# A change to a kernel

A Trainium2 kernel in raw Bass. Each change is traced through the code before it is run; then its result is given, and at the end why.

## The inputs

From the reference program:

~~~python
kernel_name = 'mk_gnn_preln_d4_gnn_r8_4fb028'
~~~

The reference program's inputs, by name, type and shape:

~~~text
x: float32 [6250, 256]
src: int32 [106250]
dst: int32 [106250]
edge_type_8: int32 [106250]
L0_gnn_W: float32 [256, 512]
L0_gnn_b: float32 [256]
L1_gnn_W_rel: float32 [8, 256, 256]
L1_gnn_W_root: float32 [256, 256]
L1_gnn_bias: float32 [256]
L1_gnn_ln_gamma: float32 [256]
L1_gnn_ln_beta: float32 [256]
L2_gnn_W: float32 [4, 256, 64]
L2_gnn_att: float32 [4, 128]
L3_gnn_W_pre: float32 [256, 256]
L3_gnn_b_pre: float32 [256]
L3_gnn_alpha_pre: float32 [256]
L3_gnn_W_mp: float32 [256, 256]
L3_gnn_b_mp: float32 [256]
L3_gnn_alpha_mp: float32 [256]
L3_gnn_W_post: float32 [256, 256]
L3_gnn_b_post: float32 [256]
~~~

## The kernel

This version passes the check below. Parts that the changes do not touch are left out, as marked.

~~~python
import concourse.bass as bass
from concourse import mybir
from contextlib import ExitStack
FP32 = mybir.dt.float32
BF16 = mybir.dt.bfloat16
I32 = mybir.dt.int32
ALU = mybir.AluOpType
ACT = mybir.ActivationFunctionType
AX = mybir.AxisListType
N, D, E = 6250, 256, 106250
R, H, F = 8, 4, 64
P = 128
NT = 50
NP = NT * P
RT = 49
LAST = N - (RT - 1) * P
CH = -(-E // P)
EP = CH * P
CG = -(-CH // P)
FULLP = E // CH
REST = E - FULLP * CH
U = 18
# ... lines 23 to 33 stand in the diff
LT = 24
OOB = 60000.0
BIG = 1.0e30
EPS = 1e-5
def wait(eng, sem, value):
    if isinstance(value, int) and value <= 0:
        return
    eng.wait_ge(sem, value)
class Chain:
    def __init__(self, eng, sem, base=0):
        self.eng, self.sem, self.base, self.n = eng, sem, base, 0
    def __call__(self, ins):
        self.n += 1
        ins.then_inc(self.sem, 1)
        self.eng.wait_ge(self.sem, self.base + self.n)
def build(nc, A, out):
    top = ExitStack()
    with top:
        def dram(name, shape, dt=FP32):
            return nc.dram_tensor(name, shape, dt).ap()
        dst_d = dram("dst_d", (CH, P))
        src_d = dram("src_d", (CH, P))
        rel_d = dram("rel_d", (CH, P))
        wgt_d = dram("wgt_d", (CH, P))
# ... lines 58 to 65 stand in the diff
        z_t = dram("z_t", (NP, H * (F + 1) + H))
        m_t = dram("m_t", (NP, D))
        def sb(name, shape, dt=FP32, ctx=top):
            return ctx.enter_context(nc.sbuf_tensor(name, shape, dt))
        X = sb("X", [P, NT, D])
        Hh = sb("Hh", [P, NT, D])
        ident = sb("ident", [P, P])
        iota = sb("iota", [P, P])
# ... lines 74 to 79 left out
        node = sb("node", [P, NT])
        last_dst = sb("last_dst", [P, NT], I32)
        stats = sb("stats", [P, NT, 6])
        rstd, nmr = sb("rstd", [P, NT]), sb("nmr", [P, NT])
        till_2 = top.enter_context(ExitStack())
        look_tile = sb("look_tile", [1, RT * LT], I32, ctx=till_2)
        ed_sb = sb("ed_sb", [P, NT * (H + 1)], ctx=till_2)
        till_1 = till_2.enter_context(ExitStack())
        item_rel = sb("item_rel", [P, IG * P], I32, ctx=till_1)
        item_wgt = sb("item_wgt", [P, IG * P], ctx=till_1)
        item_chunk = sb("item_chunk", [P, IG], I32, ctx=till_1)
        env = dict(locals())
# ... lines 92 to 98 stand in the diff
            layer1_sums(env)
        till_1.close()
        item_links(env)
        with Sums(env, "b2", WZ):
# ... lines 103 to 105 left out
        with Sums(env, "b3"):
            layer3_tables(env)
            layer3_sums(env)
class Phase:
# ... lines 110 to 117 left out
    def sb(self, name, shape, dt=FP32):
        return self.ctx.enter_context(self.nc.sbuf_tensor(f"{self.name}_{name}", shape, dt))
    def ps(self, name, shape, dt=FP32):
        return self.ctx.enter_context(self.nc.psum_tensor(f"{self.name}_{name}", shape, dt))
    def sem(self, name):
        self.sems.append(self.nc.alloc_semaphore(f"{self.name}_{name}"))
        return self.sems[-1]
def setup(env):
    nc, A = env["nc"], env["A"]
    X, ident, iota = env["X"], env["ident"], env["iota"]
    with Phase(nc, "su") as ph:
        di = ph.sb("di", [P, CH], I32)
# ... lines 130 to 139 left out
        num = ph.sb("num", [P, NT])
# ... lines 141 to 157 left out
        dls, xl, cst, fill = ph.sem("edges_in"), ph.sem("x_in"), ph.sem("const"), ph.sem("filled")
        dv, cs, bs, its, itt, itc = (ph.sem(n) for n in ("dve", "counts", "bounds", "items", "itemsT", "itemsTc"))
        fst, put, back, pl, rdy = (ph.sem(n) for n in ("floats", "put", "back", "pool", "item_put"))
        ranks, placed = ph.sem("ranks"), ph.sem("placed")
        with nc.Block() as block:
            @block.gpsimd
            def _(pool):
                chain = Chain(pool, pl)
                chain(pool.memset(ident[:, :], 0.0))
                chain(pool.affine_select(out=ident[:, :], in_=ident[:, :], compare_op=ALU.not_equal, fill=1.0,
                                         base=0, pattern=[[-1, P]], channel_multiplier=1))
                pool.iota(iota[:, :], pattern=[[1, P]], base=0, channel_multiplier=0,
                          allow_small_or_imprecise_dtypes=True).then_inc(cst, 1)
                pool.iota(ii[:, :], pattern=[[P, IG]], base=0, channel_multiplier=1,
                          allow_small_or_imprecise_dtypes=True).then_inc(cst, 1)
                pool.memset(ones[:, :], 1.0).then_inc(cst, 1)
                pool.memset(env["eps_c"][:, :], EPS).then_inc(cst, 1)
                pool.memset(X[:, RT - 1:NT, :], 0.0).then_inc(cst, 1)
                pool.wait_ge(cst, 5)
            @block.sync
            def _(sp):
                sp.wait_ge(fill, 3)
                full = FULLP * CH
                for t, name in ((di, "dst"), (si, "src"), (ti, "edge_type_8")):
                    sp.dma_start(t[0:FULLP, :], A[name][0:full].rearrange("(p f) -> p f", f=CH)).then_inc(dls, 16)
                    sp.dma_start(t[FULLP:FULLP + 1, 0:REST], A[name][full:E].rearrange("(a f) -> a f", a=1))\
                        .then_inc(dls, 16)
                sp.wait_ge(cst, 5)
                for c in range(0, RT - 1, 12):
                    sp.dma_start(X[:, c:c + 12, :], A["x"][c * P:(c + 12) * P, :].rearrange("(t p) d -> p t d", p=P))\
                        .then_inc(xl, 16)
                sp.dma_start(X[0:LAST, RT - 1, :], A["x"][(RT - 1) * P:N, :]).then_inc(xl, 16)
                for c in range(0, WR, D):
                    sp.dma_start(env["z_t"][RT * P:NP, c:min(c + D, WR)], X[:, RT, 0:min(D, WR - c)])\
                        .then_inc(put, 16)
                sp.wait_ge(fst, 1)
# ... lines 194 to 209 stand in the diff
                chain = Chain(v, dv)
                v.memset(di[:, :], int(PADDST)).then_inc(fill, 1)
                v.memset(si[:, :], 0).then_inc(fill, 1)
                v.memset(ti[:, :], 0).then_inc(fill, 1)
                v.wait_ge(fill, 3)
                v.wait_ge(dls, 16 * 6)
                chain(v.tensor_copy(df[:, :], di[:, :]))
# ... lines 217 to 220 left out
                v.scalar_tensor_tensor(out=rl[:, :], in0=sf[:, :], scalar=float(R), in1=tf[:, :],
                                       op0=ALU.mult, op1=ALU.add).then_inc(fst, 1)
                v.wait_ge(fst, 1)
                v.wait_ge(pl, 2)
                v.wait_ge(cst, 5)
# ... lines 226 to 229 left out
                v.sem_inc(cs, 1)
# ... lines 231 to 307 left out
    big = env["Hh"][:, :, :].rearrange("p t d -> p (t d)")
# ... lines 309 to 329 left out
    ld, fl = b["shifted_in"], b["filled"]
    with nc.Block() as block:
        @block.sync
        def _(sp):
            sp.wait_ge(fl, 2)
            row = lambda a: a.rearrange("(a f) -> a f", a=1)
            sp.dma_start(cur, dst.rearrange("(p f) -> p f", f=w)).then_inc(ld, 16)
            sp.dma_start(prv[0:1, 1:w], row(dst[0:w - 1])).then_inc(ld, 16)
            sp.dma_start(prv[1:P, :], dst[w - 1:n - 1].rearrange("(p f) -> p f", f=w)).then_inc(ld, 16)
            sp.dma_start(nxt[0:P - 1, :], dst[1:n - w + 1].rearrange("(p f) -> p f", f=w)).then_inc(ld, 16)
            sp.dma_start(nxt[P - 1:P, 0:w - 1], row(dst[n - w + 1:n])).then_inc(ld, 16)
            sp.wait_ge(ld, 80)
        @block.vector
        def _(v):
            chain = Chain(v, b["dve"])
            v.memset(prv, -1.0).then_inc(fl, 1)
            v.memset(nxt, -1.0).then_inc(fl, 1)
            v.wait_ge(ld, 80)
            chain(v.tensor_tensor(b["nst"][:, :], cur, prv, ALU.is_equal))
            chain(v.tensor_tensor(b["nen"][:, :], cur, nxt, ALU.is_equal))
            chain(v.tensor_scalar(b["en"][:, :], b["nen"][:, :], -1.0, 1.0, ALU.mult, ALU.add))
            b["n"] = chain.n
# ... lines 352 to 355 left out
        tf, eq, wsum, sf = b["x3"], b["x4"], b["x5"], b["x6"]
        loaded, put, fin = ph.sem("loaded"), ph.sem("put"), ph.sem("weights")
# ... lines 358 to 377 left out
            def _(pe):
                for _ in range(2 * R // H):
                    seg_carry(pe, b, H)
            @block.sync
            def _(sp):
                sp.dma_start(tf, scan_view(env["rel_d"])).then_inc(loaded, 16)
                sp.dma_start(sf, scan_view(env["src_d"])).then_inc(loaded, 16)
                sp.wait_ge(fin, 1)
                sp.dma_start(scan_view(env["wgt_d"]), eq).then_inc(put, 16)
                sp.wait_ge(put, 16)
# ... lines 388 to 393 left out
    lo = 0 if k % 2 else 1
# ... lines 395 to 437 left out
def items(env):
    nc = env["nc"]
    with Phase(nc, "it") as ph:
        cf, tl, ci = ph.sb("cf", [P, IG]), ph.sb("tl", [P, IG]), env["item_chunk"]
        rows, low = ph.sb("rows", [P, IG, 4, P]), ph.sb("low", [P, IG, P], BF16)
        pt = ph.ps("pt", [P, 4, P])
        got, idx, gat, dv, tr, cp, rd, put, put2 = (ph.sem(n) for n in (
            "got", "idx", "gathered", "dve", "tr", "cp", "rd", "put_global", "put_local"))
        with nc.Block() as block:
# ... lines 447 to 462 left out
            def _(pool):
                pool.wait_ge(idx, 1)
                for g in range(IG):
                    for k, d in enumerate(("dst_d", "src_d", "rel_d", "wgt_d")):
                        pool.indirect_dma_start(out=rows[:, g, k, :], out_offset=None, in_=env[d][:, :],
                                                in_offset=bass.IndirectOffsetOnAxis(ap=ci[:, g:g + 1], axis=0))\
                            .then_inc(gat, 16)
                pool.wait_ge(gat, 16 * 4 * IG)
            @block.vector
            def _(v):
                chain = Chain(v, dv)
                v.wait_ge(got, 32)
                v.tensor_copy(ci[:, :], cf[:, :]).then_inc(idx, 1)
                chain(v.tensor_scalar(tl[:, :], tl[:, :], float(P), None, ALU.mult))
                v.wait_ge(gat, 16 * 4 * IG)
                v.wait_ge(put, 32)
                for g in range(IG):
# ... lines 480 to 482 left out
                    v.sem_inc(rd, 1)
                    v.wait_ge(tr, g + 1)
# ... lines 485 to 487 left out
                    chain(v.tensor_copy(env["item_rel"][:, s], pt[:, 2, :]))
                    v.tensor_copy(env["item_wgt"][:, s], pt[:, 3, :]).then_inc(cp, 1)
                v.wait_ge(cp, IG)
            @block.tensor
            def _(pe):
                for g in range(IG):
                    pe.wait_ge(rd, g + 1)
                    wait(pe, cp, g)
# ... lines 496 to 654 stand in the diff
        self.var, self.mean, self.dif, self.std = (ph.sb(n, [P, NT]) for n in ("var", "mean", "dif", "std"))
        self.summed, self.rooted, self.link, self.ready = (
            ph.sem(n) for n in ("var_ready", "root_ready", "scales_link", "scales_ready"))
    def dve(self, v):
        s, c = self.env["stats"], Chain(v, self.link)
# ... lines 660 to 665 left out
        v.scalar_tensor_tensor(out=self.var[:, :], in0=self.var[:, :], scalar=1.0 / D, in1=self.dif[:, :],
                               op0=ALU.mult, op1=ALU.add).then_inc(self.summed, 1)
        v.wait_ge(self.rooted, 1)
        c(v.reciprocal(rstd[:, :], self.std[:, :]))
        c(v.scalar_tensor_tensor(out=nmr[:, :], in0=self.mean[:, :], scalar=-0.5, in1=rstd[:, :],
                                 op0=ALU.mult, op1=ALU.mult))
        v.sem_inc(self.ready, 1)
    def act(self, act):
        act.wait_ge(self.summed, 1)
        act.activation(self.std[:, :], self.var[:, :], ACT.Sqrt, bias=self.env["eps_c"][:, 0:1])\
            .then_inc(self.rooted, 1)
        act.wait_ge(self.ready, 1)
# ... lines 678 to 709 stand in the diff
    return ap.rearrange("p k q -> p (k q)")
def load_rows(sp, sem, pairs):
    for t, a in pairs:
# ... lines 713 to 721 left out
class Dense:
    def __init__(self, env, name, width, kt=2, un=2):
        self.env, self.nc, self.kt, self.width, self.un = env, env["nc"], kt, width, un
        self.ph = ph = Phase(env["nc"], name)
# ... lines 726 to 729 left out
        self.rows_ready, self.transposed, self.copied, self.products, self.taken, self.mid_done, self.link = (
            ph.sem(n) for n in ("rows_ready", "transposed", "copied", "products", "taken", "mid_done", "link"))
    def turns(self, engine, step):
        un, n = self.un, NT // self.un
        def body(j, last=False):
# ... lines 735 to 741 left out
        ident = self.env["ident"]
        def transpose(a):
            pe.wait_ge(self.rows_ready, a.t + 1)
            wait(pe, self.copied, a.t - 1)
            for k in range(self.kt):
                last = pe.transpose(self.psT[a.u][:, k, :], self.rows[:, a.u, k, :], ident[:, :])
            last.then_inc(self.transposed, 1)
# ... lines 749 to 782 left out
    def dve(self, v, pre, post, npre, npost, end=None, nend=0):
# ... lines 784 to 796 left out
        def step(a, left):
            base = 2 * npre if a.first else n * a.t + 2 * npre - nend
            if left == 2:
                do_pre(Tile(self.un, a.j, a.k + 2), base)
                base = base + npre
            if not left:
                base = base - npre
# ... lines 804 to 814 left out
GL = 5
def tile_stores(d, sp, parts):
# ... lines 817 to 821 left out
                sp.dma_start(target(t), slots[:, u, :]).then_inc(sems[u], 16)
    for _, sems, _ in parts:
        for s in sems:
# ... lines 825 to 831 stand in the diff
        wT = ph.sb("wT", [P, 4, D])
        bias = ph.sb("bias", [P, D])
        nring = ph.sb("nring", [P, 2 * GL], I32)
        ag = ph.sb("ag", [P, 2 * GL, D])
        res = ph.sb("res", [P, 2, D])
        pw = ph.ps("pw", [P, 4, P])
        ld, wt, wc, nr, go = (ph.sem(n) for n in ("loaded", "w_transposed", "w_copied", "ring", "go"))
        turn = ph.sem("turn")
        sc = Scales(env, ph)
        gs = [ph.sem(f"gathered{i}") for i in range(2 * GL)]
        with nc.Block() as block:
            @block.sync
            def _(sp):
                for a in range(2):
                    sp.dma_start(wn[:, a, :, :], A["L0_gnn_W"][a * P:(a + 1) * P, :].rearrange("p (k q) -> p k q", q=P))\
                        .then_inc(ld, 16)
                load_rows(sp, ld, [(bias[:, :], A["L0_gnn_b"])])
            @block.vector
            def _(v):
# ... lines 851 to 859 left out
                def post(a, c):
# ... lines 861 to 863 left out
                    v.sem_inc(turn, 1)
                    return v.bn_stats(tile_of(env["stats"], t), tile_of(X, t))
# ... lines 866 to 869 left out
            def _(pe):
                pe.wait_ge(ld, 48)
                for a in range(2):
                    wait(pe, wc, a)
                    for k in range(4):
                        last = pe.transpose(pw[:, k, :], wn[:, a, k, :], env["ident"][:, :])
                    last.then_inc(wt, 1)
                pe.wait_ge(wc, 2)
                d.pe(pe, lambda k: wT[:, k, :])
            @block.scalar
            def _(act):
                d.act(act)
# ... lines 882 to 902 stand in the diff
def layer1_tables(env):
    nc, A = env["nc"], env["A"]
    q = R // 2
    with Phase(nc, "t1") as ph:
        w = env["Hh"][:, 0:2 * R, :].rearrange("p (k t) d -> p k (t d)", k=2)
# ... lines 908 to 912 left out
        ld, ready, trn, cpy = ph.sem("loaded"), ph.sem("rows_ready"), ph.sem("transposed"), ph.sem("copied")
        began, lb = ph.sem("sums_begun"), ph.sem("bias_in")
        mm = [ph.sem(f"products{i}") for i in range(2)]
        out = [ph.sem(f"out{i}") for i in range(2)]
        st = [ph.sem(f"stored{i}") for i in range(2)]
        view = env["rel_t"].rearrange("(n r) d -> n (r d)", r=R)
        with nc.Block() as block:
            @block.sync
            def _(sp):
                load_rows(sp, lb, [(bias[:, :], A["L1_gnn_bias"])])
                for r in range(R):
                    sp.dma_start(w[:, :, r * D:(r + 1) * D],
                                 A["L1_gnn_W_rel"][r, :, :].rearrange("(k p) o -> p k o", p=P)).then_inc(ld, 16)
# ... lines 926 to 932 left out
            def _(pool):
                pool.wait_ge(lb, 16)
                pool.tensor_copy(env["sums"][:, :, :], bias[:, :].unsqueeze(1).to_broadcast([P, NT, D]))\
                    .then_inc(began, 1)
                pool.wait_ge(began, 1)
            @block.vector
            def _(v):
                def body(t):
                    v.wait_ge(mm[0], t + 1)
                    wait(v, st[0], 16 * t)
                    v.tensor_copy(o[:, 0, :], psO[0][:, :]).then_inc(out[0], 1)
                body(0)
                with v.Fori(1, NT) as t:
                    body(t)
# ... lines 947 to 949 left out
                def transpose(t, u):
                    pe.wait_ge(ready, t + 1)
                    wait(pe, cpy, t - 1)
                    for k in range(2):
                        last = pe.transpose(psT[u][:, k * P:(k + 1) * P], rows[:, u, k, :], env["ident"][:, :])
                    last.then_inc(trn, 1)
# ... lines 956 to 1007 left out
HS = H * U
NG = ITEMS // U
NA = 4
# ... lines 1011 to 1016 left out
        filled, loaded, dv, rdy, put = (ph.sem(n) for n in ("filled", "loaded", "link", "ready", "put"))
        src = env["item_gdst_d"]
        full = (IG - 1) * P
# ... lines 1020 to 1060 left out
def attention(env):
    nc, sums = env["nc"], env["sums"]
    W = 3 * H
# ... lines 1064 to 1077 left out
        fd, fe, one = ph.sb("fd", [1, H]), ph.sb("fe", [1, H]), ph.sb("one", [1, P])
# ... lines 1079 to 1082 left out
        ps = [ph.ps(f"ps{i}", [P, 512]) for i in range(NA)]
        pd, pe_t, px, pm = (ph.ps(n, [P, 512]) for n in ("pd", "pe_t", "px", "pm"))
        ed = pd[:, 0:U * W].rearrange("p (k q h) -> p k h q", q=3, h=H)
        tots = pm[0:1, 0:4 * HS].rearrange("p (q h s) -> p q h s", q=4, h=H)
        back, facs = pm[0:HS, 4 * HS:4 * HS + 2], pm[:, 4 * HS + 4:4 * HS + 4 + H]
        const, past, go, staged, cols, link, selected, looked, scored, turned, ev_in = (ph.sem(n) for n in (
            "const", "past", "go", "staged", "columns", "link", "selected", "looked_up", "scored", "scores_turned",
            "scores_in"))
# ... lines 1091 to 1096 left out
        gs = [ph.sem(f"gathered{i}") for i in range(2)]
# ... lines 1098 to 1385 left out
class Sums:
    def __init__(self, env, name, width=D):
        self.env, self.name, self.width, self.ctx = env, name, width, ExitStack()
    def __enter__(self):
        self.env["sums"] = self.ctx.enter_context(
            self.env["nc"].sbuf_tensor(f"{self.name}_sums", [P, NT, self.width], FP32))
        return self
    def __exit__(self, *a):
        self.ctx.close()
NS = 6
NB = 3
# ... lines 1397 to 1401 left out
    def __init__(self, env, ph, table, idx, weighted, G=None):
        self.env, self.nc, self.table, self.idx, self.weighted = env, env["nc"], table, idx, weighted
# ... lines 1404 to 1407 left out
        self.ps = [ph.ps(f"ps{i}", [P, D]) for i in range(NS)]
        self.staged, self.go, self.built, self.products, self.added = (
            ph.sem(n) for n in ("staged", "go", "selections", "products", "added"))
        self.gs = [ph.sem(f"gathered{k}") for k in range(U)]
# ... lines 1412 to 1444 left out
            v.tensor_scalar(self.S[:, k % NS, :], self.env["iota"][:, :], self.r_dst[:, c:c + 1],
                            self.r_wgt[:, c:c + 1], ALU.is_equal, ALU.mult).then_inc(self.built, 1)
        else:
            v.tensor_scalar(self.S[:, k % NS, :], self.env["iota"][:, :], self.r_dst[:, c:c + 1], None,
                            ALU.is_equal).then_inc(self.built, 1)
# ... lines 1450 to 1452 left out
        to = tile_of(self.env["sums"], tile)
# ... lines 1454 to 1461 left out
def layer1_sums(env):
    nc, A, X, sums = env["nc"], env["A"], env["X"], env["sums"]
    W = D + 2 * H
# ... lines 1465 to 1470 left out
        cv, gl, y = ph.sb("cv", [P, D]), ph.sb("gl", [P, D]), ph.sb("y", [P, D])
# ... lines 1472 to 1476 left out
        ld, wr, ones, link, turn = (ph.sem(n) for n in ("loaded", "weights", "ones", "link", "turn"))
        normed1, turned1, copied1, root, conv, gelu, updated = (ph.sem(n) for n in (
            "rows_normed", "rows_turned", "rows_copied", "root_products", "conv", "gelu", "x_updated"))
# ... lines 1480 to 1482 left out
        st = [ph.sem(f"stored{i}") for i in range(NB)]
# ... lines 1484 to 1486 left out
            def _(pool):
                m.groups(pool, lambda g, n: m.gather(pool, g, n))
# ... lines 1489 to 1644 left out
                def transpose(rows, ps, sem):
                    for k in range(2):
                        last = pe.transpose(ps[:, k * P:(k + 1) * P], rows[:, k * P:(k + 1) * P], ident[:, :])
                    last.then_inc(sem, 1)
# ... lines 1649 to 1688 left out
    nc, A, X, Hh, sums = env["nc"], env["A"], env["X"], env["Hh"], env["sums"]
    with Phase(nc, "a3") as ph:
        m = Turns(env, ph, env["m_t"], env["item_src"], False)
        w, b, one = ph.sb("w", [P, 2, D]), ph.sb("b", [1, D]), ph.sb("one", [1, P])
# ... lines 1693 to 1695 left out
        ld, ones, link = ph.sem("loaded"), ph.sem("ones"), ph.sem("link")
        rows, turned, copied, product, out = (ph.sem(n) for n in (
            "rows_ready", "rows_turned", "rows_copied", "products_out", "out_ready"))
        st, tail = [ph.sem(f"stored{i}") for i in range(NB)], [ph.sem(f"stored_last{i}") for i in range(NB)]
        with nc.Block() as block:
            @block.gpsimd
            def _(pool):
                m.groups(pool, lambda g, n: m.gather(pool, g, n))
# ... lines 1704 to 1805 left out
    nc, X = env["nc"], env["X"]
    with Phase(nc, "aa") as ph:
        den, rec, o = ph.sb("den", [P, GL, H]), ph.sb("rec", [P, GL, H]), ph.sb("o", [P, GL, D])
        link, turn, fin = ph.sem("link"), ph.sem("turn"), ph.sem("stats_in")
        sc = Scales(env, ph)
# ... lines 1811 to 1828 left out
                        v.bn_stats(tile_of(env["stats"], GL * n + k), tile_of(X, GL * n + k)).then_inc(fin, 1)
# ... lines 1830 to 1832 left out
            def _(act):
                sc.act(act)
# ... lines 1835 to 1838 left out
    nc, A, X, Hh = env["nc"], env["A"], env["X"], env["Hh"]
# ... lines 1840 to 1844 left out
        ld = ph.sem("loaded")
        with nc.Block() as block:
            @block.sync
            def _(sp):
                sp.dma_start(w[:, :, :], A["L3_gnn_W_pre"].rearrange("(k p) o -> p k o", p=P)).then_inc(ld, 16)
                load_rows(sp, ld, [(bias[:, :], A["L3_gnn_b_pre"]), (alpha[:, :], A["L3_gnn_alpha_pre"])])
            @block.vector
            def _(v):
                v.wait_ge(ld, 48)
                def post(a, c):
                    t, u, h = a.t, a.u, a.h
                    c(v.tensor_tensor(x[:, u, :], d.psO[u][:, :], bias[:, :], ALU.add))
                    return prelu(v, c, tile_of(Hh, t), x[:, u, :], alpha[:, :], tmp[:, u, :])
                d.dve(v, None, post, 0, 2)
            @block.tensor
            def _(pe):
                pe.wait_ge(ld, 48)
                d.pe(pe, lambda k: w[:, k, :])
            @block.scalar
            def _(act):
                d.act(act, pre=lambda a: normed(env, act, flat(d.rows[:, a.u, :, :]), a.t))
# ... lines 1866 to 1869 left out
        ld, clear = ph.sem("loaded"), ph.sem("sums_cleared")
        st = [ph.sem(f"stored{i}") for i in range(2)]
        with nc.Block() as block:
            @block.gpsimd
            def _(pool):
                pool.memset(env["sums"][:, :, :], 0.0).then_inc(clear, 1)
                pool.wait_ge(clear, 1)
            @block.sync
            def _(sp):
                sp.dma_start(w[:, :, :], A["L3_gnn_W_mp"].rearrange("(k p) o -> p k o", p=P)).then_inc(ld, 16)
                load_rows(sp, ld, [(bias[:, :], A["L3_gnn_b_mp"])])
                tile_stores(d, sp, [(o, st, lambda t: env["m_t"][bass.ds(t * P, P), :])])
            @block.vector
            def _(v):
                v.wait_ge(ld, 32)
                def post(a, c):
                    t, u, h = a.t, a.u, a.h
                    wait(v, st[u], 16 * h)
                    return v.tensor_tensor(o[:, u, :], d.psO[u][:, :], bias[:, :], ALU.add)
                d.dve(v, None, post, 0, 0)
            @block.tensor
            def _(pe):
                pe.wait_ge(ld, 32)
                d.pe(pe, lambda k: w[:, k, :])
            @block.scalar
            def _(act):
                d.act(act, pre=lambda a: act.copy(flat(d.rows[:, a.u, :, :]), tile_of(Hh, a.t)))
# ... lines 1897 to 1914 left out
~~~

## The check

Each version is built for the chip and then run in the instruction-level simulator with its race detector on. The run must end, and the outputs must be finite and agree with the reference within bounds. A version can fail by a data race, a semaphore race, a deadlock, NaN or inf, wrong values, a read of memory that it has not written, or a refusal by the build. The simulator fills memory that was never written with NaN and refuses most reads of bytes that still belong to an earlier tile.

## Change 1, to the kernel above

~~~diff
--- before.py
+++ after.py
@@ -23,11 +23,7 @@
 ITEMS = U * RT
 assert ITEMS >= CH + RT - 1
 IG = -(-ITEMS // P)
-LC, LCH = 125, 850
-LG = -(-LCH // P)
-LU = 25
-LP = 9
-NHI, NLO = 98, 64
+NLO = 64
 PADDST = 8191.0
 LAG = 4
 TS = 20
@@ -58,8 +54,7 @@
         item_gdst_d = dram("item_gdst_d", (ITEMS, P))
         item_ldst_d = dram("item_ldst_d", (ITEMS, P), BF16)
         link_d = dram("link_d", (ITEMS, P + 3))
-        last_d = dram("last_d", (NHI * NLO,))
-        pack_d = dram("pack_d", (E,), I32)
+        pack_d = dram("pack_d", (CH, P), I32)
         item_d = dram("item_d", (3, IG * P))
         h_d = dram("h_d", (NP, D))
         rel_t = dram("rel_t", (NP * R, D))
@@ -92,7 +87,9 @@
         setup(env)
         seg_weights(env)
         items(env)
-        last_edges(env)
+        with Sums(env, "r0", D) as _:
+            env["R0"] = env["sums"][:, :, :].rearrange("p t d -> p (t d)")
+            last_edges(env)
         layer0(env)
         with Sums(env, "b1"):
             layer1_tables(env)
@@ -194,16 +191,19 @@
                 for n, (t, d) in enumerate(((df, "dst_d"), (sf, "src_d"), (rl, "rel_d"))):
                     sp.dma_start(env[d].rearrange("c e -> (c e)").rearrange("(p f) -> p f", f=CH), t[:, :])\
                         .then_inc(put, 16)
-                sp.dma_start(env["pack_d"][0:FULLP * CH].rearrange("(p f) -> p f", f=CH), di[0:FULLP, :]).then_inc(put, 16)
-                sp.dma_start(env["pack_d"][FULLP * CH:E].rearrange("(a f) -> a f", a=1), di[FULLP:FULLP + 1, 0:REST])\
+                pack = env["pack_d"].rearrange("c e -> (c e)")
+                sp.dma_start(pack[0:FULLP * CH].rearrange("(p f) -> p f", f=CH), di[0:FULLP, :]).then_inc(put, 16)
+                sp.dma_start(pack[FULLP * CH:E].rearrange("(a f) -> a f", a=1), di[FULLP:FULLP + 1, 0:REST])\
                     .then_inc(put, 16)
+                sp.dma_start(pack[E:EP].rearrange("(a f) -> a f", a=1),
+                             X[P - 1:P, RT, 0:EP - E].bitcast(I32)).then_inc(put, 16)
                 sp.wait_ge(itc, 1)
                 for k in range(3):
                     sp.dma_start(env["item_d"][k, :].rearrange("(g p) -> g p", p=P), itT[:, k, :]).then_inc(rdy, 16)
                 sp.wait_ge(rdy, 48)
                 sp.dma_start(rrow[0:1, 0, :], env["item_d"][1:2, :]).then_inc(back, 16)
                 sp.dma_start(rrow[0:1, 1, :], env["item_d"][2:3, :]).then_inc(back, 16)
-                sp.wait_ge(put, 48 + 32 + 32)
+                sp.wait_ge(put, 48 + 32 + 48)
                 sp.wait_ge(xl, 80)
             @block.vector
             def _(v):
@@ -496,159 +496,166 @@
                     for k in range(4):
                         last = pe.transpose(pt[:, k, :], rows[:, g, k, :], env["ident"][:, :])
                     last.then_inc(tr, 1)
+KC = 30
+GR = CH // KC + 1
+NCOL = GR * KC
+GB = 10
+LB = 7
 def last_edges(env):
-    nc, A = env["nc"], env["A"]
+    nc, A, X, Hh = env["nc"], env["A"], env["X"], env["Hh"]
+    banks = -(-GR // GB)
     with Phase(nc, "le") as ph:
-        rw = ph.sb("rw", [P, LG, LC], I32)
-        rf = ph.sb("rf", [P, LG, LC])
-        ci = ph.sb("ci", [LC, LG * P], I32)
-        chi, clo = ph.sb("chi", [LC, LG * P]), ph.sb("clo", [LC, LG * P])
-        tmpi = ph.sb("tmpi", [LC, LG * P], I32)
-        ohh = ph.sb("ohh", [LC, 2, LU, NHI], BF16)
-        ohl = ph.sb("ohl", [LC, 2, LU, NLO], BF16)
-        rlo = ph.sb("rlo", [LC, 2, LP])
-        vi = ph.sb("vi", [NHI, NLO], I32)
-        T, T1, nf = (ph.sb(n, [NHI, NLO]) for n in ("T", "T1", "nf"))
-        pt = ph.ps("pt", [LC, P])
-        pp = [ph.ps(f"pp{i}", [NHI, 512]) for i in range(2)]
-        ld, tr, cp, dv, rd, hi_s, lo_s, mm, lp, fin, put, cv, cols = (
-            ph.sem(n) for n in ("ld", "tr", "cp", "dve", "rd", "hi_ready", "lo_ready", "sums", "loop", "fin", "put",
-                                "conv", "columns"))
-        chunk, ci2, num, m = (ph.sb("chunk", [P, NT]), ph.sb("ci2", [P, NT], I32), ph.sb("num", [P, NT]),
-                              ph.sb("m", [P, NT]))
-        big = env["Hh"][:, :, :].rearrange("p t d -> p (t d)")
-        pk = big[:, 0:RT * LC].rearrange("p (t e) -> p t e", e=LC)
-        pk2 = big[:, RT * LC:2 * RT * LC].rearrange("p (t e) -> p t e", e=LC)
-        z, back, gat, ready, io, staged, go = (ph.sem(n) for n in (
-            "zeroed", "back", "gathered", "chunks", "iota", "staged", "go"))
-        groups = LCH // LU
+        rw, rf = ph.sb("rw", [P, LB, P], I32), ph.sb("rf", [P, LB, P])
+        ci, part = ph.sb("ci", [P, LB * P], I32), ph.sb("part", [P, 2, NCOL], I32)
+        lo, hi = ph.sb("lo", [P, NCOL, 2], BF16), ph.sb("hi", [P, NCOL, 2], BF16)
+        nlo, scale = ph.sb("nlo", [P, P], BF16), ph.sb("scale", [P, KC, 2], BF16)
+        ohl, ohh = ph.sb("ohl", [P, 2, KC, P], BF16), ph.sb("ohh", [P, 2, KC, NT], BF16)
+        hit = ph.sb("hit", [P, 2, KC, NT], BF16)
+        vi, vf = ph.sb("vi", [P, GR, NT], I32), ph.sb("vf", [P, GR, NT])
+        vb, base = ph.sb("vb", [P, GR, NT]), ph.sb("base", [P, GR])
+        T, none, num = ph.sb("T", [P, NT]), ph.sb("none", [P, NT]), ph.sb("num", [P, NT])
+        chunk = ph.sb("chunk", [P, NT], I32)
+        big = env["R0"][:, :]
+        pk = big[:, 0:2 * LB * P].rearrange("p (b t e) -> p b t e", b=2, t=LB).bitcast(I32)
+        ps_, pd_ = (big[:, (2 + i) * LB * P:(3 + i) * LB * P].rearrange("p (t e) -> p t e", t=LB).bitcast(I32)
+                    for i in range(2))
+        pm = big[:, 4 * LB * P:5 * LB * P].rearrange("p (t e) -> p t e", t=LB)
+        pt = [ph.ps(f"pt{i}", [P, 512]) for i in range(2)]
+        pp = [ph.ps(f"pp{i}", [P, 512]) for i in range(banks)]
+        ld, rd, cst, cv, tr, cp, dv, cols = (ph.sem(n) for n in (
+            "ld", "padded", "const", "floats", "transposed", "copied", "dve", "columns"))
+        eq, lo_s, hi_s, mm = (ph.sem(n) for n in ("equal", "lo_ready", "hi_ready", "sums"))
+        ready, gat, found, st, hn, put = (ph.sem(n) for n in ("chunks", "gathered", "found", "stats", "rows_done", "put"))
+        sc = Scales(env, ph)
+        batches = [(a, min(a + LB, RT)) for a in range(0, RT, LB)]
         with nc.Block() as block:
             @block.sync
             def _(sp):
                 sp.wait_ge(rd, 1)
-                full = (LG - 1) * P
-                sp.dma_start(rw[:, 0:LG - 1, :], A["src"][0:full * LC].rearrange("(g p f) -> p g f", p=P, f=LC))\
+                full, rest = (LB - 1) * P, CH - 1 - (LB - 1) * P
+                sp.dma_start(rw[:, 0:LB - 1, :], A["src"][0:full * P].rearrange("(g p f) -> p g f", p=P, f=P))\
                     .then_inc(ld, 16)
-                sp.dma_start(rw[0:LCH - full, LG - 1, :], A["src"][full * LC:E].rearrange("(p f) -> p f", f=LC))\
+                sp.dma_start(rw[0:rest, LB - 1, :], A["src"][full * P:(CH - 1) * P].rearrange("(p f) -> p f", f=P))\
                     .then_inc(ld, 16)
-                sp.wait_ge(fin, 1)
-                sp.dma_start(env["last_d"].rearrange("(h l) -> h l", l=NLO), T[:, :]).then_inc(put, 16)
-                sp.wait_ge(put, 16)
-                with nc.allow_non_contiguous_dma("one value per node"):
-                    sp.dma_start(chunk[:, 0:RT], env["last_d"].rearrange("(t p) -> p t", p=P)).then_inc(back, 16)
-                sp.wait_ge(back, 16)
+                sp.dma_start(rw[rest:rest + 1, LB - 1, 0:E - (CH - 1) * P],
+                             A["src"][(CH - 1) * P:E].rearrange("(a f) -> a f", a=1)).then_inc(ld, 16)
+                for c in range(0, NT, 10):
+                    sp.wait_ge(hn, c + 10)
+                    sp.dma_start(env["h_d"][c * P:(c + 10) * P, :].rearrange("(t p) d -> p t d", p=P),
+                                 Hh[:, c:c + 10, :]).then_inc(put, 16)
+                sp.wait_ge(put, 80)
+            @block.gpsimd
+            def _(pool):
+                pool.iota(nlo[:, :], pattern=[[1, P]], base=0, channel_multiplier=0,
+                          allow_small_or_imprecise_dtypes=True).then_inc(cst, 1)
+                pool.iota(base[:, :], pattern=[[KC, GR]], base=0, channel_multiplier=0,
+                          allow_small_or_imprecise_dtypes=True).then_inc(cst, 1)
+                pool.iota(env["node"][:, :], pattern=[[P, NT]], base=0, channel_multiplier=1,
+                          allow_small_or_imprecise_dtypes=True).then_inc(cst, 1)
+                for k in range(KC):
+                    pool.memset(scale[:, k, :], 2.0 ** (8 * (k + 1) - 127)).then_inc(cst, 1)
+                pool.wait_ge(ready, 1)
+                for n, (a, b) in enumerate(batches):
+                    wait(pool, found, n - 1)
+                    for t in range(a, b):
+                        pool.indirect_dma_start(out=pk[:, n % 2, t - a, :], out_offset=None, in_=env["pack_d"][:, :],
+                                                in_offset=bass.IndirectOffsetOnAxis(ap=chunk[:, t:t + 1], axis=0))\
+                            .then_inc(gat, 16)
             @block.vector
             def _(v):
                 chain = Chain(v, dv)
-                v.memset(rw[:, LG - 1, :], 12287).then_inc(rd, 1)
-                v.memset(pk, 0.0).then_inc(z, 1)
-                v.memset(chunk[:, :], 0.0).then_inc(z, 1)
-                v.wait_ge(ld, 32)
+                v.memset(rw[:, LB - 1, :], int(PADDST)).then_inc(rd, 1)
+                v.wait_ge(ld, 48)
                 v.tensor_copy(rf[:, :, :], rw[:, :, :]).then_inc(cv, 1)
-                for g in range(LG):
-                    v.wait_ge(tr, g + 1)
-                    v.tensor_copy(ci[:, g * P:(g + 1) * P], pt[:, :]).then_inc(cp, 1)
-                v.wait_ge(cp, LG)
-                chain(v.tensor_scalar(tmpi[:, :], ci[:, :], 6, None, ALU.arith_shift_right))
-                chain(v.tensor_copy(chi[:, :], tmpi[:, :]))
-                chain(v.tensor_scalar(tmpi[:, :], ci[:, :], NLO - 1, None, ALU.bitwise_and))
-                chain(v.tensor_copy(clo[:, :], tmpi[:, :]))
-                v.sem_inc(cols, 1)
-                chain(v.memset(T[:, :], 0.0))
-                def build(j, b):
+                for g, n in ((0, 4), (4, 3)):
+                    v.wait_ge(tr, g // 4 + 1)
+                    chain(v.tensor_copy(ci[:, g * P:(g + n) * P], pt[g // 4][:, 0:n * P]))
+                chain(v.tensor_scalar(part[:, 0, :], ci[:, 0:NCOL], P - 1, None, ALU.bitwise_and))
+                chain(v.tensor_scalar(part[:, 1, :], ci[:, 0:NCOL], 7, None, ALU.arith_shift_right))
+                for k, t in enumerate((lo, hi)):
+                    chain(v.tensor_copy(t[:, :, :], part[:, k, :].unsqueeze(2).to_broadcast([P, NCOL, 2])))
+                v.wait_ge(cst, 3 + KC)
+                def pairs(a):
+                    return a.rearrange("p (n e) -> p n e", e=2)
+                def one_hots(j):
+                    b = j % 2
+                    s = slice(j * KC, (j + 1) * KC)
                     wait(v, mm, j - 1)
-                    for k in range(LU):
-                        v.tensor_scalar(ohh[:, b, k, :], env["iota"][0:LC, 0:NHI], chi[:, bass.ds(j * LU + k, 1)],
-                                        2.0 ** (8 * (k + 1) - 127), ALU.is_equal, ALU.mult).then_inc(hi_s, 1)
-                    v.tensor_tensor(ohl[:, b, LP:LU, :],
-                                    env["iota"][0:LC, 0:NLO].unsqueeze(1).to_broadcast([LC, LU - LP, NLO]),
-                                    clo[:, bass.ds(j * LU + LP, LU - LP)].unsqueeze(2).to_broadcast([LC, LU - LP, NLO]),
-                                    ALU.is_equal).then_inc(hi_s, 1)
-                def merge(j, b):
-                    c = Chain(v, lp, 5 * j)
-                    v.wait_ge(mm, j + 1)
-                    c(v.tensor_scalar(vi[:, :], pp[b][:, 0:NLO].bitcast(I32), 26, None, ALU.logical_shift_right))
-                    c(v.tensor_scalar(nf[:, :], vi[:, :], 0.0, None, ALU.is_equal))
-                    c(v.tensor_scalar(T1[:, :], T[:, :], float(LU), None, ALU.subtract))
-                    c(v.tensor_tensor(T1[:, :], T1[:, :], nf[:, :], ALU.mult))
-                    c(v.tensor_tensor(T[:, :], T1[:, :], vi[:, :], ALU.add))
-                build(0, 0)
-                with v.Fori(0, groups // 2 - 1) as i:
-                    build(2 * i + 1, 1)
-                    merge(2 * i, 0)
-                    build(2 * i + 2, 0)
-                    merge(2 * i + 1, 1)
-                build(groups - 1, 1)
-                merge(groups - 2, 0)
-                merge(groups - 1, 1)
-                chain(v.tensor_scalar(T[:, :], T[:, :], float(LU * (groups - 1)), 0.0, ALU.add, ALU.max))
-                v.sem_inc(fin, 1)
-                v.wait_ge(back, 16)
-                chain(v.tensor_scalar(m[:, :], chunk[:, :], 0.0, OOB, ALU.is_equal, ALU.mult))
-                chain(v.scalar_tensor_tensor(out=num[:, :], in0=chunk[:, :], scalar=-1.0, in1=m[:, :],
-                                             op0=ALU.add, op1=ALU.add))
-                v.tensor_copy(ci2[:, :], num[:, :]).then_inc(ready, 1)
-                v.wait_ge(io, 1)
-                v.wait_ge(gat, 16 * RT)
-                pki, pk2i = pk.bitcast(I32), pk2.bitcast(I32)
-                chain(v.tensor_scalar(pk2i, pki, 8191, None, ALU.bitwise_and))
-                chain(v.tensor_scalar(pki, pki, 13, None, ALU.logical_shift_right))
-                for t in range(RT):
-                    ins = v.scalar_tensor_tensor(out=pk2[:, t, :], in0=pk2i[:, t, :], scalar=env["node"][:, t:t + 1],
-                                                 in1=pki[:, t, :], op0=ALU.is_equal, op1=ALU.mult)
-                    ins.then_inc(cp, 1)
-                v.wait_ge(cp, LG + RT)
-                chain(v.memset(num[:, :], OOB))
-                chain(v.tensor_reduce(num[:, 0:RT], pk2, AX.X, ALU.max))
-                chain(v.tensor_tensor(num[:, :], num[:, :], m[:, :], ALU.add))
+                    shape = [P, KC, NT // 2, 2]
+                    v.tensor_tensor(hit[:, b, :, :].rearrange("p k (n e) -> p k n e", e=2),
+                                    pairs(nlo[:, 0:NT]).unsqueeze(1).to_broadcast(shape),
+                                    hi[:, s, :].unsqueeze(2).to_broadcast(shape), ALU.is_equal).then_inc(eq, 1)
+                    full = [P, KC, P // 2, 2]
+                    v.tensor_tensor(ohl[:, b, :, :].rearrange("p k (n e) -> p k n e", e=2),
+                                    pairs(nlo[:, :]).unsqueeze(1).to_broadcast(full),
+                                    lo[:, s, :].unsqueeze(2).to_broadcast(full), ALU.is_equal).then_inc(lo_s, 1)
+                    v.wait_ge(eq, j + 1)
+                    v.tensor_tensor(ohh[:, b, :, :].rearrange("p k (n e) -> p k n e", e=2),
+                                    hit[:, b, :, :].rearrange("p k (n e) -> p k n e", e=2),
+                                    scale[:, :, :].unsqueeze(2).to_broadcast(shape), ALU.mult).then_inc(hi_s, 1)
+                def chunks(i):
+                    a, b = i * GB, min((i + 1) * GB, GR)
+                    v.wait_ge(mm, b)
+                    chain(v.tensor_scalar(flat(vi[:, a:b, :]), pp[i][:, 0:(b - a) * NT].bitcast(I32), 26, None,
+                                          ALU.logical_shift_right))
+                    chain(v.tensor_copy(vf[:, a:b, :], vi[:, a:b, :]))
+                    chain(v.scalar_tensor_tensor(out=vb[:, a:b, :], in0=vf[:, a:b, :], scalar=0.0,
+                                                 in1=base[:, a:b].unsqueeze(2).to_broadcast([P, b - a, NT]),
+                                                 op0=ALU.is_gt, op1=ALU.mult))
+                    chain(v.tensor_tensor(vb[:, a:b, :], vb[:, a:b, :], vf[:, a:b, :], ALU.add))
+                for j in range(GR):
+                    one_hots(j)
+                    if j % GB == 2 and j > GB:
+                        chunks(j // GB - 1)
+                chunks(banks - 1)
+                chain(v.tensor_reduce(T[:, :], vb[:, :, :].rearrange("p g t -> p t g"), AX.X, ALU.max))
+                chain(v.tensor_scalar(num[:, :], T[:, :], 1.0, 0.0, ALU.subtract, ALU.max))
+                chain(v.tensor_copy(chunk[:, :], num[:, :]))
+                v.sem_inc(ready, 1)
+                chain(v.tensor_scalar(none[:, :], T[:, :], 0.0, float(N), ALU.is_equal, ALU.mult))
+                def find(n, a, b):
+                    w = b - a
+                    v.wait_ge(gat, 16 * b)
+                    chain(v.tensor_scalar(ps_[:, 0:w, :], pk[:, n % 2, 0:w, :], 8191, None, ALU.bitwise_and))
+                    chain(v.tensor_scalar(pd_[:, 0:w, :], pk[:, n % 2, 0:w, :], 13, None, ALU.logical_shift_right))
+                    v.sem_inc(found, 1)
+                    for t in range(a, b):
+                        chain(v.scalar_tensor_tensor(out=pm[:, t - a, :], in0=ps_[:, t - a, :],
+                                                     scalar=env["node"][:, t:t + 1], in1=pd_[:, t - a, :],
+                                                     op0=ALU.is_equal, op1=ALU.mult))
+                    chain(v.tensor_reduce(num[:, a:b], pm[:, 0:w, :], AX.X, ALU.max))
+                chain(v.memset(num[:, :], 0.0))
+                done = 0
+                for n, (a, b) in enumerate(batches):
+                    for t in range(done, min(NT, done + (20 if n == 0 else 10))):
+                        v.bn_stats(tile_of(env["stats"], t), tile_of(X, t)).then_inc(st, 1)
+                        done = t + 1
+                    if n == 4:
+                        v.wait_ge(st, NT)
+                        sc.dve(v)
+                    find(n, a, b)
+                chain(v.tensor_tensor(num[:, :], num[:, :], none[:, :], ALU.max))
                 chain(v.tensor_copy(env["last_dst"][:, :], num[:, :]))
-            @block.gpsimd
-            def _(pool):
-                pool.iota(env["node"][:, :], pattern=[[P, NT]], base=0, channel_multiplier=1,
-                          allow_small_or_imprecise_dtypes=True).then_inc(io, 1)
-                pool.wait_ge(cols, 1)
-                def build(j, b):
-                    wait(pool, mm, j - 1)
-                    pool.sem_inc(go, 1)
-                    pool.tensor_copy(rlo[:, b, :], clo[:, bass.ds(j * LU, LP)]).then_inc(staged, 1)
-                    pool.wait_ge(staged, j + 1)
-                    pool.sem_inc(go, 1)
-                    for k in range(LP):
-                        pool.tensor_scalar(ohl[:, b, k, :], env["iota"][0:LC, 0:NLO], rlo[:, b, k:k + 1], None,
-                                           ALU.is_equal).then_inc(lo_s, 1)
-                build(0, 0)
-                build(1, 1)
-                with pool.Fori(1, groups // 2) as i:
-                    build(2 * i, 0)
-                    build(2 * i + 1, 1)
-                lim = pool.to_reg(LCH - 1)
-                pool.wait_ge(z, 2)
-                pool.wait_ge(ready, 1)
-                for t in range(RT):
-                    pool.indirect_dma_start(out=pk.bitcast(I32)[:, t, :], out_offset=None,
-                                            in_=env["pack_d"].rearrange("(c e) -> c e", e=LC),
-                                            in_offset=bass.IndirectOffsetOnAxis(ap=ci2[:, t:t + 1], axis=0),
-                                            bounds_check=lim, oob_is_err=False).then_inc(gat, 16)
-                pool.wait_ge(gat, 16 * RT)
+            @block.scalar
+            def _(act):
+                sc.act(act)
+                for t in range(NT):
+                    normed(env, act, tile_of(Hh, t), t).then_inc(hn, 1)
             @block.tensor
             def _(pe):
                 pe.wait_ge(cv, 1)
-                for g in range(LG):
-                    wait(pe, cp, g)
-                    pe.transpose(pt[:, :], rf[:, g, :], env["ident"][:, :]).then_inc(tr, 1)
-                def sums(j, b):
-                    pe.wait_ge(hi_s, (LU + 1) * (j + 1))
-                    pe.wait_ge(lo_s, LP * (j + 1))
-                    wait(pe, lp, 5 * j - 9)
-                    for k in range(LU):
-                        last = pe.matmul(pp[b][:, 0:NLO], ohh[:, b, k, :], ohl[:, b, k, :], start=(k == 0),
-                                         stop=(k == LU - 1))
+                for g in range(LB):
+                    last = pe.transpose(pt[g // 4][:, g % 4 * P:(g % 4 + 1) * P], rf[:, g, :], env["ident"][:, :])
+                    if g in (3, LB - 1):
+                        last.then_inc(tr, 1)
+                for j in range(GR):
+                    b, c = j % 2, j % GB * NT
+                    pe.wait_ge(lo_s, j + 1)
+                    pe.wait_ge(hi_s, j + 1)
+                    for k in range(KC):
+                        last = pe.matmul(pp[j // GB][:, c:c + NT], ohl[:, b, k, :], ohh[:, b, k, :], start=(k == 0),
+                                         stop=(k == KC - 1))
                     last.then_inc(mm, 1)
-                sums(0, 0)
-                sums(1, 1)
-                with pe.Fori(1, groups // 2) as i:
-                    sums(2 * i, 0)
-                    sums(2 * i + 1, 1)
 class Scales:
     def __init__(self, env, ph):
         self.env = env
@@ -678,32 +685,6 @@
 def normed(env, act, out, t):
     return act.activation(out, tile_of(env["X"], t), ACT.Relu, bias=env["nmr"][:, bass.ds(t, 1)],
                           scale=env["rstd"][:, bass.ds(t, 1)])
-def first_norm(env):
-    nc, X, Hh = env["nc"], env["X"], env["Hh"]
-    with Phase(nc, "n0") as ph:
-        sc = Scales(env, ph)
-        hn, put, st = ph.sem("rows_done"), ph.sem("put"), ph.sem("stats")
-        with nc.Block() as block:
-            @block.vector
-            def _(v):
-                with v.Fori(0, NT // 10) as j:
-                    for u in range(10):
-                        v.bn_stats(tile_of(env["stats"], 10 * j + u), tile_of(X, 10 * j + u)).then_inc(st, 1)
-                v.wait_ge(st, NT)
-                sc.dve(v)
-            @block.scalar
-            def _(act):
-                sc.act(act)
-                with act.Fori(0, NT // 10) as j:
-                    for u in range(10):
-                        normed(env, act, tile_of(Hh, 10 * j + u), 10 * j + u).then_inc(hn, 1)
-            @block.sync
-            def _(sp):
-                for c in range(0, NT, 10):
-                    sp.wait_ge(hn, c + 10)
-                    sp.dma_start(env["h_d"][c * P:(c + 10) * P, :].rearrange("(t p) d -> p t d", p=P),
-                                 Hh[:, c:c + 10, :]).then_inc(put, 16)
-                sp.wait_ge(put, 80)
 def tile_of(a, t):
     return a[:, bass.ds(t, 1), :].rearrange("p a d -> p (a d)")
 def flat(ap):
@@ -825,7 +806,6 @@
             sp.wait_ge(s, 16 * NT // 2)
 def layer0(env):
     nc, A, X, Hh = env["nc"], env["A"], env["X"], env["Hh"]
-    first_norm(env)
     d = Dense(env, "l0", D, kt=4, un=2 * GL)
     with d.ph as ph:
         wn = ph.sb("wn", [P, 2, 4, P])
@@ -882,21 +862,19 @@
                 sc.act(act)
             @block.gpsimd
             def _(pool):
-                lim_n = pool.to_reg(N - 1)
                 def body(j):
                     for half in range(2):
                         a, b = half * GL, (half + 1) * GL
                         wait(pool, d.rows_ready, 2 * GL * (j - 1) + b)
                         pool.sem_inc(go, 1)
-                        pool.memset(ag[:, a:b, :], 0.0).then_inc(nr, 1)
                         pool.tensor_copy(nring[:, a:b], env["last_dst"][:, bass.ds(2 * GL * j + a, GL)])\
                             .then_inc(nr, 1)
-                        pool.wait_ge(nr, 4 * j + 2 * half + 2)
+                        pool.wait_ge(nr, 2 * j + half + 1)
                         pool.sem_inc(go, 1)
                         for k in range(a, b):
                             pool.indirect_dma_start(out=ag[:, k, :], out_offset=None, in_=env["h_d"][:, :],
-                                                    in_offset=bass.IndirectOffsetOnAxis(ap=nring[:, k:k + 1], axis=0),
-                                                    bounds_check=lim_n, oob_is_err=False).then_inc(gs[k], 16)
+                                                    in_offset=bass.IndirectOffsetOnAxis(ap=nring[:, k:k + 1], axis=0))\
+                                .then_inc(gs[k], 16)
                 body(0)
                 with pool.Fori(1, NT // (2 * GL)) as j:
                     body(j)
~~~

### Trace

1. The diff, hunk by hunk.
 - Constants: `LC, LCH, LG, LU, LP, NHI` go, `NLO` stays.
 - DRAM: `last_d` goes, `pack_d` becomes `(CH, P)` I32.
 - `build`: `last_edges` now runs inside `with Sums(env, "r0", D) as _:`, with `env["R0"]` a flat view of that tensor.
 - `setup`, sync: `pack` is a flat view, one padding DMA from `X[P - 1:P, RT, 0:EP - E]` is added, and the final `put` wait becomes 48+32+48.
 - `last_edges` is rewritten: new SBUF tensors, PSUM `pt0..1` and `pp0..2`, new semaphores, and the layer-0 norm moved in.
 - `first_norm` and its call go.
 - `layer0`, pool: the `ag` memset, the bounds check and half the `nr` increments go.

2. Constants. CH = 831, since 830·128 = 106240 and 10 edges remain. EP = 106368, so EP−E = 118. FULLP = 127 and REST = 713. ITEMS = 18·49 = 882, so IG = 7. KC = 30, GR = 27+1 = 28, NCOL = 840 and banks = 3. Whether an omitted line still names a removed constant is not visible.

3. `pack_d`. Does every element get written? 127·831 = 105537, plus 713 gives 106250, plus 118 gives 106368 = 831·128. The padding source is X tile 49, zeroed by the pool `memset(X[:, RT - 1:NT, :], 0.0)`. Sync has passed `sp.wait_ge(cst, 5)` by then, and no DMA writes tile 49. The `put` count is 3 (floats) + 2 (z_t, if WR spans two pieces, which agrees with the old 32) + 3 DMAs, or 128 = 48+32+48. This closes.

4. Loading `src`. `rw[:, LB - 1, :]` is memset to 8191 before `rd`. Three DMAs then follow: 768 full rows, 62 rows and one row of 10. That is `ld` 48, which Vector waits for. The last 840−831 columns hold 8191, giving hi = 63 (outside 0..49), so they match nothing. The transposes fill `pt[0]` with 4 blocks (512 fp32, one bank) and `pt[1]` with 3. `tr` reaches 1 at g = 3 and 2 at g = 6, matching `g // 4 + 1`. Vector reads bank 0 while TensorE writes bank 1. This closes.

5. One-hots. `cst` counts 3 iotas + 30 memsets = 33 = `3 + KC`. For j = 0, `wait(v, mm, -1)` is skipped. For j = 2 the wait is mm ≥ 1, so matmul group 0 is done with buffer 0. For j = 27 it is mm ≥ 26. `ohh` reads `hit` after eq ≥ j+1. TensorE waits lo_s and hi_s ≥ j+1. Values to 127 are exact in bf16. This closes.

6. PSUM accumulation. Group j writes columns `j % GB * NT` onward in `pp[j // GB]`; the widest end is 500 ≤ 512. The Trainium skill says that the first matmul of a group clears the bits over the whole bank but leaves the data. Each earlier group in the bank is finished by then, so its sums survive. `chunks(0)` runs at j = 12 after mm ≥ 10, `chunks(1)` at j = 22 after mm ≥ 20 and `chunks(2)` at the end after mm ≥ 28. TensorE is on another bank each time.

7. Decoding. A column counts at most 128 hits, so the biased exponent lies in 8(k+1)..8(k+1)+7, at most 247. Lower columns add just over half a unit at most, so no carry leaves the byte. A shift by 26 gives k+1. `vb` is 30g+k+1 and T reaches 831 at most, so chunk indices run 0..830, inside `pack_d`. This closes.

8. Gather and find. Batches are 7 tiles; `pk` has two slots. For batch 2 the pool waits found ≥ 1, which Vector raises after the chained reads of slot 0. Vector waits `gat` 16·b, covering all gathers of the batch; the pool has issued batch n+1 into the same semaphore, though. With n = 0, `v.wait_ge(gat, 112)` can be met partly by batch-1 DMAs, because `wait(pool, found, 0)` lets batch 1 issue before found 1. The Trainium skill warns of exactly this: two DMAs in flight on one semaphore can fill the count before the earlier one has landed. A semaphore race is therefore a real finding, if the build succeeds.

9. Layer-0 tail. Nodes without edges take `none` = 6250. Row 6250 of `h_d` is a zero row of X normalised to 0, and sync stores all 50 tiles (5 × 16 = 80). So the removed memset and bounds check are covered. `nr` is raised once per half: 2j+half+1 matches.

10. SBUF space. Does `r0` fit beside the rest? Per partition, live during `last_edges`:
 - X, Hh and r0_sums: 3 × 50·256·4 = 153600.
 - ident and iota: 1024, total 154624.
 - node, last_dst, rstd, nmr: 800, and stats 1200, total 156624.
 - look_tile 49·24·4 = 4704 (one partition, but reserved on all) and ed_sb 1000, total 162328.
 - item_rel and item_wgt 7168, item_chunk 28, total 169524; `till_1` closes only after `layer1_sums`.

11. The new phase:
 - rw, rf and ci: 3 × 3584 = 10752.
 - part 6720, lo and hi 2 × 3360, total 24192.
 - nlo 256, scale 120, total 24568.
 - ohl 2·30·128·2 = 15360, ohh and hit 2 × 6000, total 51928.
 - vi, vf, vb 3 × 5600 = 16800, total 68728.
 - base 112, T, none, num and chunk 800, total 69640.
 - `Scales` var, mean, dif, std 800, total 70440.

12. Together 169524 + 70440 = 239964 bytes, leaving out unprinted constants, which only add. The Trainium skill gives 224 KiB = 229376 bytes active per partition, about 208 KiB = 212992 usable. The sum is over by 10588 bytes against the larger figure and 26972 against the smaller. Does any lifetime reduce it? `Sums.__enter__` allocates the full `[P, NT, self.width]` FP32 before `last_edges` opens its phase. Every phase tensor is requested in one `Phase` context before the block, and none is released early. The scratch uses only 5·7·128 floats (17920 bytes) of `r0`, but the whole 51200 is held. Hh is now live for the norm output and cannot be shared. The suspicion stands.

13. Ranking. The allocation fails while the kernel is being built, on every schedule. The shared `gat` semaphore of step 8 would show only in a run. The forecast is a build refusal for lack of SBUF space in `last_edges`.

Verdict before the run: the build refuses it (chance of passing: 5 in 100).

### Result

The version was refused by the build.

~~~text
AssertionError: ran out of SBUF while allocating tensor le_ohl (dt.bfloat16[128, 2, 30, 128]); need 15360B, have 6536B (base=222808, top=229344)
  line 1890, in kernel: build(nc, args, out)
  line 92, in build: last_edges(env)
  line 512, in last_edges: ohl, ohh = ph.sb("ohl", [P, 2, KC, P], BF16), ph.sb("ohh", [P, 2, KC, NT], BF16)
  line 116, in sb: return self.ctx.enter_context(self.nc.sbuf_tensor(f"{self.name}_{name}", shape, dt))
~~~

## Trying a fix

Step 12 found this. At `le_ohl` the message has base 222808, needs 15360B and has 6536B below top 229344. The phase total in step 11 sets the shortage, and `Sums(env, "r0", D)` sets it off. Step 8's shared `gat` needs a semaphore per slot.

~~~diff
--- before.py
+++ after.py
@@ -88,5 +88,5 @@
         seg_weights(env)
         items(env)
-        with Sums(env, "r0", D) as _:
+        with Sums(env, "r0", -(-5 * LB * P // NT)) as _:
             env["R0"] = env["sums"][:, :, :].rearrange("p t d -> p (t d)")
             last_edges(env)
@@ -512,6 +512,7 @@
         ohl, ohh = ph.sb("ohl", [P, 2, KC, P], BF16), ph.sb("ohh", [P, 2, KC, NT], BF16)
         hit = ph.sb("hit", [P, 2, KC, NT], BF16)
-        vi, vf = ph.sb("vi", [P, GR, NT], I32), ph.sb("vf", [P, GR, NT])
-        vb, base = ph.sb("vb", [P, GR, NT]), ph.sb("base", [P, GR])
+        vi, base = ph.sb("vi", [P, GR, NT], I32), ph.sb("base", [P, GR])
+        early = Hh[:, :, :].rearrange("p t d -> p (t d)")
+        vf, vb = (early[:, i * GR * NT:(i + 1) * GR * NT].rearrange("p (g t) -> p g t", t=NT) for i in range(2))
         T, none, num = ph.sb("T", [P, NT]), ph.sb("none", [P, NT]), ph.sb("num", [P, NT])
         chunk = ph.sb("chunk", [P, NT], I32)
@@ -526,5 +527,6 @@
             "ld", "padded", "const", "floats", "transposed", "copied", "dve", "columns"))
         eq, lo_s, hi_s, mm = (ph.sem(n) for n in ("equal", "lo_ready", "hi_ready", "sums"))
-        ready, gat, found, st, hn, put = (ph.sem(n) for n in ("chunks", "gathered", "found", "stats", "rows_done", "put"))
+        ready, found, st, hn, put = (ph.sem(n) for n in ("chunks", "found", "stats", "rows_done", "put"))
+        gat = [ph.sem(f"gathered{i}") for i in range(2)]
         sc = Scales(env, ph)
         batches = [(a, min(a + LB, RT)) for a in range(0, RT, LB)]
@@ -561,5 +563,5 @@
                         pool.indirect_dma_start(out=pk[:, n % 2, t - a, :], out_offset=None, in_=env["pack_d"][:, :],
                                                 in_offset=bass.IndirectOffsetOnAxis(ap=chunk[:, t:t + 1], axis=0))\
-                            .then_inc(gat, 16)
+                            .then_inc(gat[n % 2], 16)
             @block.vector
             def _(v):
@@ -616,5 +618,5 @@
                 def find(n, a, b):
                     w = b - a
-                    v.wait_ge(gat, 16 * b)
+                    v.wait_ge(gat[n % 2], 16 * LB * (n // 2 + 1))
                     chain(v.tensor_scalar(ps_[:, 0:w, :], pk[:, n % 2, 0:w, :], 8191, None, ALU.bitwise_and))
                     chain(v.tensor_scalar(pd_[:, 0:w, :], pk[:, n % 2, 0:w, :], 13, None, ALU.logical_shift_right))
~~~

Width 90 makes `r0` 18000 bytes and saves 33200; `vf` and `vb` in `Hh` save 11200. The message's base then ends near 224280, below 229344. Their last read precedes `ready`, hence ScalarE's writes to `Hh`. With `gat[n % 2]`, batch n + 2 increments only after `found`, so after the counted wait; all seven batches hold seven tiles. The risk left is a fault in the never-run one-hot and PSUM code. Chance of passing: 77 in 100.

The patched version passed the check.

The run confirms that the build now fits and that the version is correct in the simulator; it was not run on a chip. The patch cures the fault: `r0` shrinks to its use, and `vf` and `vb` borrow `Hh` before `normed` writes it, so no overlap is given up. The run does not prove the `gat` split by itself, since no run had the shared semaphore in a program that built. No printed line needs the same mending.

## Why change 1 failed

Every `nc.sbuf_tensor` allocation must fit between the address already reached and the top, and a tensor counts until its context closes, however little of it is used; the message applies this rule. Before the change the chunk tables `pk` and `pk2` were views of `Hh`, and no `r0` was held beside the phase, so the phase as it then stood fitted.

On a chip. The build refuses this version, so no program exists and nothing reaches a chip.

The trace in hindsight. Step 12 decided it, from the printed sizes of steps 10 and 11; its 239964 is a floor, since the left-out lines only add.

Step 12 is false in "Hh is now live for the norm output and cannot be shared": `normed` first writes `Hh` after `sc.act` waits on its own `self.ready`, which `sc.dve` raises at `n == 4`, when the first-stage buffers are dead. The patched version relies on that. Step 6 is false in "TensorE is on another bank each time": at `chunks(2)`, mm ≥ 28 means that all its sums are finished.

Step 3 rested on the unprinted `WR`, step 12 on the unprinted body of `Phase`. Step 8's finding against the shared `gat` is right by the code but was not run: the increments of batch 1 are ordered neither after the wait of batch 0 nor after the increments that it counts. In the patched version batch n + 2 is the next to use the same semaphore, and it is issued after `found` has followed that wait.

To carry over. When a change adds on-chip tensors, widens them or holds one longer, add up every allocation live at that point and compare with the partition limit before tracing order. Check also that the working tensors are really views into the scratch.
